# A change to a kernel

A Trainium2 kernel in raw Bass. Each change is traced through the code before it is run; then its result is given, and at the end why.

## The inputs

From the reference program:

~~~python
kernel_name = 'mk_gnn_preln_d1_gnn_r32_bf7e59'
~~~

The reference program's inputs, by name, type and shape:

~~~text
x: float32 [3125, 128]
src: int32 [103125]
dst: int32 [103125]
L0_gnn_Wq: float32 [2, 128, 128]
L0_gnn_bq: float32 [2, 128]
L0_gnn_Wk: float32 [2, 128, 128]
L0_gnn_bk: float32 [2, 128]
L0_gnn_Wv: float32 [2, 128, 128]
L0_gnn_bv: float32 [2, 128]
L0_gnn_Wo: float32 [2, 128, 128]
L0_gnn_bo: float32 [2, 128]
L0_gnn_Wpos: float32 [2, 128, 128]
L0_gnn_bpos: float32 [2, 128]
L0_gnn_Wdeg: float32 [2, 1, 128]
L0_gnn_bdeg: float32 [2, 128]
L0_gnn_ln1_g: float32 [2, 128]
L0_gnn_ln1_b: float32 [2, 128]
L0_gnn_ln2_g: float32 [2, 128]
L0_gnn_ln2_b: float32 [2, 128]
L0_gnn_W1: float32 [2, 128, 512]
L0_gnn_b1: float32 [2, 512]
L0_gnn_W2: float32 [2, 512, 128]
L0_gnn_b2: float32 [2, 128]
~~~

## The kernel

This version passes the check below. Parts that the changes do not touch are left out, as marked.

~~~python
from contextlib import ExitStack
import numpy as np
import concourse.bass as bass
from concourse import mybir
F32 = mybir.dt.float32
BF16 = mybir.dt.bfloat16
I32 = mybir.dt.int32
U32 = mybir.dt.uint32
U8 = mybir.dt.uint8
ALU = mybir.AluOpType
ACT = mybir.ActivationFunctionType
AX = mybir.AxisListType.X
ENG = mybir.EngineType
P = 128
N, D, H, L, FF = 3125, 128, 8, 2, 512
HD = D // H
E = 103125
BLOCKS = -(-N // P)
NP = BLOCKS * P
TAIL = N - (BLOCKS - 1) * P
TILES = -(-E // P)
G = 4
RING = 4
STEPS = TILES - 1 + BLOCKS
ROUNDS = -(-STEPS // (G * RING))
GROUPS = ROUNDS * RING
STEPS_P = GROUPS * G
PADS = STEPS_P - STEPS
TILES_P = STEPS_P - (BLOCKS - 1)
SC = -(-(STEPS_P + G * RING) // P)
TC = -(-TILES_P // P)
FC = FF // P
STEP_CONSTS = 6
CONSTS = 15
KV = 2 * D
AGG = D + H
CB = 4
CHUNK_SIZES = (2, 4, 4, 4, 4, 4, 3)
CHUNKS = [(sum(CHUNK_SIZES[:c]), size) for c, size in enumerate(CHUNK_SIZES)]
NCH = len(CHUNKS)
LO = 64
HI = NP // LO
POOL_ROUNDS = 3
LAG_LN2, LAG_W1, LAG_W2, LAG_LN1, LAG_QKV, LAG_Q = 1, 1, 2, 2, 3, 4
HT = 52
HSTEPS = -(-TILES // HT)
HE = HSTEPS * HT
W_POS, W_QKV, W_O, W_1, W_2 = 0, D, 4 * D, 5 * D, 5 * D + FF
W_COLS = W_2 + FC * D
V_G1, V_B1, V_G2, V_B2, V_POS, V_DEG, V_FF = range(W_COLS, W_COLS + 7)
W_ALL = V_FF + FC
R_QKV, R_O, R_2 = 0, 3 * D, 4 * D
R_ALL = 5 * D
def slots(post, pre):
    return range(0 if post is not None else LAG_LN1, NCH + (LAG_Q if pre is not None else LAG_W2))
def turn_numbers():
    numbers = {}
    for phase in range(L + 1):
        post, pre = (phase - 1 if phase else None), (phase if phase < L else None)
        for i in slots(post, pre):
            for l, which, lag in ((post, "out", 0), (post, "ln2", LAG_LN2), (pre, "ln1", LAG_LN1)):
                if l is not None and 0 <= i - lag < NCH:
                    numbers[l, which, i - lag] = len(numbers)
    return numbers
TURN = turn_numbers()
def given(g, low, high=GROUPS * L * G):
    return not isinstance(g, int) or low <= g < high
def build(nc, x_in, src_flat, src_tiles, dst_tiles, dst_last, weights, rows, wdeg_in, out):
    with ExitStack() as ctx:
        def sb(name, shape, dt=F32):
            return ctx.enter_context(nc.sbuf_tensor(name, shape, dt))
        def sem(name):
            return ctx.enter_context(nc.semaphore(name))
        bank = [ctx.enter_context(nc.psum_tensor(f"bank{i}", [P, 512], F32)) for i in range(8)]
        kv_table = [nc.dram_tensor(f"kv_table{l}", [NP, KV], F32, kind="Internal").ap() for l in range(L)]
        iota_free = sb("iota_free", [P, P])
        ones = sb("ones", [P, P])
        ident = sb("ident", [P, P])
        ident_bf = sb("ident_bf", [P, P], BF16)
        eps = sb("eps", [P, 1])
        zeros = sb("zeros", [P, BLOCKS * H])
        valid = sb("valid", [LO, HI])
        w = [sb(f"w{l}", [P, W_ALL]) for l in range(L)]
        row = [sb(f"row{l}", [P, R_ALL]) for l in range(L)]
# ... lines 85 to 100 left out
        minus_half = sb("minus_half", [P, CB])
# ... lines 102 to 104 left out
        degrow = sb("degrow", [1, NP])
        rel = sb("rel", [P, SC * P])
        srcidx = sb("srcidx", [P, SC * P], U32)
        blockrow = sb("blockrow", [1, SC * P], I32)
        idx = sb("idx", [P, RING, G], U32)
        kvr = sb("kvr", [P, RING, G, KV])
        onehot = sb("onehot", [P, RING, G, P])
        onehotT = sb("onehotT", [P, 2, G, P], BF16)
        prod = sb("prod", [P, G, D])
        att = sb("att", [P, 2, G * H])
        attc = sb("attc", [P, 2, G * H])
        attnan = sb("attnan", [P, 2, G * H], U8)
        msg = sb("msg", [P, 2, G, AGG])
        last_i = sb("last_i", [P, TC], I32)
        last_f = sb("last_f", [P, TC])
        thr = sb("thr", [P, BLOCKS - 1])
        blockno = sb("blockno", [P, BLOCKS - 1])
        before = sb("before", [P, BLOCKS - 1, TC])
        count = sb("count", [P, BLOCKS - 1])
        first = sb("first", [P, BLOCKS - 1])
        stepno = sb("stepno", [P, SC])
# ... lines 126 to 155 left out
        s_w = sem("s_w")
        s_const = sem("s_const")
# ... lines 158 to 196 left out
        s_xn1 = sem("s_xn1")
# ... lines 198 to 220 left out
        s_bo = sem("s_bo")
# ... lines 222 to 224 left out
        s_idx = [sem(f"s_idx{r}") for r in range(RING)]
        s_kv = [sem(f"s_kv{r}") for r in range(RING)]
        s_seen = sem("s_seen")
        s_oh = sem("s_oh")
        s_ohT_ps = sem("s_ohT_ps")
        s_ohT = sem("s_ohT")
        s_qe = sem("s_qe")
        s_prod = sem("s_prod")
        s_att = sem("s_att")
        s_clip = sem("s_clip")
        s_attc = sem("s_attc")
        s_ex = sem("s_ex")
        s_msg = sem("s_msg")
        s_agg_ps = sem("s_agg_ps")
        s_agg = sem("s_agg")
        def chunk_cols(c):
            b0, nb = CHUNKS[c]
            return slice(b0 * P, (b0 + nb) * P)
        def chunk_bank(i, c):
            return bank[i][:, 0:CHUNKS[c][1] * D].rearrange("p (b c) -> p b c", c=D)
        def chunk_blocks(t, c):
            b0, nb = CHUNKS[c]
            return t[:, b0:b0 + nb, :]
        def blocks_by(c):
            return CHUNKS[c][0] + CHUNKS[c][1]
        def project_bank(l, b):
            return bank[4 + b % 4 if l == 0 else 6 + b % 2]
        def pos_bank(l, c):
            return bank[2 + c % 2 if l == 0 else 4]
        def agg_bank(r, j):
            return bank[4 + 2 * (r % 2) + j // 2][:, j % 2 * AGG:(j % 2 + 1) * AGG]
        def read_blocks(engine, g):
            return nc.values_load_multi_w_load_instructions(blockrow[0:1, bass.ds(g * G, G)], engines=(engine,), min_val=0, max_val=BLOCKS - 1,
                                                             skip_runtime_bounds_check_because="a count of the blocks after the first")[1]
        program = ctx.enter_context(nc.Block())
        @program.sync
        def _(sp):
            sp.dma_start(last_i[:], dst_last).then_inc(s_last, 16)
            sp.dma_start(src_nat, src_flat).then_inc(s_src, 16)
            sp.dma_start(x0[:], x_in.rearrange("(b p) c -> p b c", p=P)).then_inc(s_x, 16)
            for l in range(L):
                sp.dma_start(w[l][:], weights[l]).then_inc(s_w, 16)
                sp.dma_start(row[l][:], rows[l:l + 1, :].broadcast_to([P, R_ALL])).then_inc(s_w, 16)
            sp.dma_start(wdeg[:], wdeg_in).then_inc(s_w, 16)
            sp.wait_ge(s_blockT, 1)
            sp.dma_start(blockrow[0:1, :].rearrange("a (c i) -> a c i", i=P), blockT[:].rearrange("c (a i) -> c a i", a=1)).then_inc(s_blockrow, 16)
# ... lines 271 to 284 left out
        def _(pool):
            def iota(t, pattern, base, per_partition=0):
                pool.iota(t[:], pattern, base=base, channel_multiplier=per_partition, allow_small_or_imprecise_dtypes=True).then_inc(s_const, 1)
            iota(thr, [[P, BLOCKS - 1]], P)
            iota(blockno, [[1, BLOCKS - 1]], 1)
            iota(stepno, [[P, SC]], 0, 1)
            pool.memset(ones[:], 1.0).then_inc(s_const, 1)
            pool.memset(ident[:], 0.0).then_inc(s_const, 1)
            pool.wait_ge(s_const, 5)
            pool.affine_select(out=ident[:], in_=ident[:], compare_op=ALU.not_equal, fill=1.0, base=0, pattern=[[-1, P]], channel_multiplier=1).then_inc(s_const, 1)
            for t, value in ((ident_bf, 0.0), (valid, 1.0), (eps, 1e-5), (zeros, 0.0), (minus_half, -0.5)):
                pool.memset(t[:], value).then_inc(s_const, 1)
            iota(digit, [[1, LO], [0, HT]], 0)
            iota(iota_free, [[1, P]], 0)
            pool.wait_ge(s_const, 11)
            pool.affine_select(out=ident_bf[:], in_=ident_bf[:], compare_op=ALU.not_equal, fill=1.0, base=0, pattern=[[-1, P]], channel_multiplier=1).then_inc(s_const, 1)
            pool.affine_select(out=valid[:], in_=valid[:], compare_op=ALU.is_ge, fill=0.0, base=N - 1, pattern=[[-LO, HI]], channel_multiplier=-1).then_inc(s_const, 1)
            pool.wait_ge(s_tileno, 1)
            for rows_of, tiles in ((step_dst, dst_tiles), (step_src, src_tiles)):
                for c in range(SC):
                    pool.indirect_dma_start(rows_of[:, c * P:(c + 1) * P], None, tiles, bass.IndirectOffsetOnAxis(ap=tileno[:, c:c + 1], axis=0)).then_inc(s_rows, 16)
            pool.wait_ge(s_rows, 16 * 2 * SC)
            pool.tensor_copy(step_dst_f, step_dst).then_inc(s_rows_f, 1)
            pool.tensor_copy(step_src_f, step_src).then_inc(s_rows_f, 1)
            pool.wait_ge(s_rows_f, 1)
            pool.wait_ge(s_block128, 1)
            by_step = step_dst_f.rearrange("p (c e) -> p c e", e=P)
            pool.tensor_tensor(by_step, by_step, block128[:].unsqueeze(2).broadcast_to([P, SC, P]), ALU.subtract).then_inc(s_rows_f, 1)
            def rstd_chunk(norm, c, s_var, var, s_done):
                b0, nb = CHUNKS[c]
                pool.wait_ge(s_var, var)
                pool.tensor_scalar(var_eps[:, norm - 1, b0:b0 + nb], mv[:, b0:b0 + nb, 1], 1e-5, None, ALU.add).then_inc(s_var_eps, 1)
                eps_added[0] += 1
                pool.wait_ge(s_var_eps, eps_added[0])
                pool.tensor_tensor(rstd[:, b0:b0 + nb], var_eps[:, norm - 1, b0:b0 + nb], minus_half[:, 0:nb], ALU.pow).then_inc(s_done, 1)
            def residual(l, c):
                pool.wait_ge(s_xn2, l * BLOCKS + blocks_by(c))
                xc = chunk_blocks(x, c)
                pool.tensor_tensor(xc, xc, row[l][:, R_2:R_2 + D].unsqueeze(1).broadcast_to([P, CHUNKS[c][1], D]), ALU.add).then_inc(s_b2, 1)
                if l == L - 1:
                    pool.wait_ge(s_b2, l * NCH + c + 1)
                    pool.tensor_tensor(xc, xc, chunk_blocks(x0, c), ALU.add).then_inc(s_x0, 1)
            def gather_round(l, staged, pads=0):
                for r in range(RING):
                    pool.wait_ge(s_idx[r], staged)
                    pool.sem_inc(s_seen, 1)
                    for j in range(G - (pads if r == RING - 1 else 0)):
                        pool.indirect_dma_start(kvr[:, r, j, :], None, kv_table[l], bass.IndirectOffsetOnAxis(ap=idx[:, r, j:j + 1], axis=0)).then_inc(s_kv[r], 16)
            eps_added = [0]
            for l in range(L):
                pool.wait_ge(s_table, 16 * NCH * (l + 1))
                with pool.Fori(0, (ROUNDS - 1) // POOL_ROUNDS) as it:
                    for u in range(POOL_ROUNDS):
                        gather_round(l, it * POOL_ROUNDS + (l * ROUNDS + u + 1))
                gather_round(l, (l + 1) * ROUNDS, pads=PADS)
                pool.wait_ge(s_xn1, (l + 1) * BLOCKS)
                pool.tensor_tensor(x[:], x[:], row[l][:, R_O:R_O + D].unsqueeze(1).broadcast_to([P, BLOCKS, D]), ALU.add).then_inc(s_bo, 1)
                for i in slots(l, l + 1 if l + 1 < L else None):
                    if 0 <= i - LAG_LN2 < NCH:
                        residual(l, i - LAG_LN2)
                    if l + 1 < L and 0 <= i - LAG_LN1 < NCH:
                        rstd_chunk(1, i - LAG_LN1, s_var1, (l + 1) * BLOCKS + blocks_by(i - LAG_LN1), s_rstd1)
                    if i < NCH:
                        rstd_chunk(2, i, s_var2, l * BLOCKS + blocks_by(i), s_rstd2)
        @program.tensor
        def _(pe):
            pe.wait_ge(s_const, STEP_CONSTS)
            pe.wait_ge(s_count, 1)
            pe.matmul(bank[0][:, 0:BLOCKS - 1], ones[:], count[:], start=True, stop=True).then_inc(s_first_ps, 1)
            pe.wait_ge(s_block, 1)
            pe.transpose(bank[1][0:SC, 0:P], block[:], ident[:]).then_inc(s_blockT_ps, 1)
            pe.wait_ge(s_const, CONSTS)
            def hist_step(k, buf, start=False, stop=False):
                pe.wait_ge(s_hist_oh, k + 1)
                for t in range(HT):
                    mm = pe.matmul(bank[2][0:LO, 0:HI], oh_low[:, buf, :, t], oh_high[:, buf, :, t], start=start and t == 0, stop=stop and t == HT - 1)
                mm.then_inc(s_hist_mm, 1)
            def turn_rows(which, k):
                rows_f = (step_dst_f, step_src_f)[which]
                for c in range(k * CB, min(SC, (k + 1) * CB)):
                    mm = pe.transpose(bank[4 + 2 * which + k][:, c % CB * P:(c % CB + 1) * P], rows_f[:, c * P:(c + 1) * P], ident[:])
                mm.then_inc(s_rowsT_ps, 1)
            def hist_pairs(low_pair, high_pair):
                with pe.Fori(low_pair, high_pair) as i:
                    hist_step(2 * i + 1, 1)
                    hist_step(2 * i + 2, 0)
# ... lines 371 to 379 left out
            pe.wait_ge(s_deg, 1)
            pe.transpose(bank[2][0:HI, 0:LO], deg[:], ident[0:LO, 0:LO]).then_inc(s_degT_ps, 1)
            pe.wait_ge(s_degsum, 1)
            pe.matmul(bank[3][:, 0:1], ones[0:LO, :], degsum[:], start=True, stop=True).then_inc(s_degsum_ps, 1)
            def turn(l, which, c):
                if which == "out":
                    pe.wait_ge(s_norm, l * NCH + c + 1)
                elif which == "ln1":
                    pe.wait_ge(s_xn1, l * BLOCKS + blocks_by(c))
                else:
                    pe.wait_ge(s_xn2, l * BLOCKS + blocks_by(c))
                t = TURN[l, which, c]
                if t >= 2:
                    pe.wait_ge(s_xnT, t - 1)
                b0, nb = CHUNKS[c]
                for b in range(nb):
                    mm = pe.transpose(bank[t % 2][:, b * P:(b + 1) * P], xn[:, b0 + b, :], ident[:])
                mm.then_inc(s_tp, 1)
            def pos(l, c):
                pe.wait_ge(s_xnT, TURN[l, "ln1", c] + 1)
# ... lines 400 to 405 left out
                if l >= 1 and c + LAG_LN1 - LAG_W1 < NCH:
                    pe.wait_ge(s_gelu, ((l - 1) * NCH + c + LAG_LN1 - LAG_W1 + 1) * FC - 1)
                o = pos_bank(l, c)[:, 0:CHUNKS[c][1] * P]
                pe.matmul(o, w[l][:, W_POS:W_POS + D], xnT[:, chunk_cols(c)], start=True, stop=False)
                pe.matmul(o, wdeg[0:1, l, :], degrow[0:1, chunk_cols(c)], start=False, stop=True).then_inc(s_xp_ps, 1)
            def project(l, c):
                pe.wait_ge(s_xpT, l * NCH + c + 1)
                b0, nb = CHUNKS[c]
                banks = 4 if l == 0 else 2
                for b in range(b0, b0 + nb):
                    if b >= banks:
                        pe.wait_ge(s_qkv, l * BLOCKS + b - banks + 1)
                    pe.matmul(project_bank(l, b)[:, 0:3 * D], xnT[:, b * P:(b + 1) * P], w[l][:, W_QKV:W_QKV + 3 * D], start=True, stop=True).then_inc(s_qkv_ps, 1)
            def edge_turn(l, g, r):
                n = l * GROUPS + g
                pe.wait_ge(s_oh, n + 1)
                view = onehot[:, r, :, :].bitcast(BF16).rearrange("p j (n two) -> p j n two", two=2)
                for j in range(G):
                    mm = pe.transpose(bank[r % 2][:].bitcast(BF16)[:, j * P:(j + 1) * P], view[:, j, :, 1], ident_bf[:])
                mm.then_inc(s_ohT_ps, 1)
            def edge_q(l, g, r, blocks):
                n = l * GROUPS + g
                pe.wait_ge(s_ohT, n + 1)
                for j in range(G):
                    for part in range(3):
                        mm = pe.matmul(bank[2 + r % 2][:, j * D:(j + 1) * D], onehotT[:, r % 2, j, :],
                                       qp[:, bass.ds(blocks[j], 1), part, :].rearrange("p a c -> p (a c)"), start=part == 0, stop=part == 2)
                mm.then_inc(s_qe, 1)
            def edge_sum(l, g, r):
                n = l * GROUPS + g
                pe.wait_ge(s_msg, n + 1)
                for j in range(G):
                    mm = pe.matmul(agg_bank(r, j), onehot[:, r, j, :], msg[:, r % 2, j, :], start=True, stop=True)
                mm.then_inc(s_agg_ps, 1)
            def edge_iteration(l, g, r):
                if given(g, 0, GROUPS - 1):
                    edge_q(l, g + 1, (r + 1) % RING, read_blocks(ENG.PE, g + 1))
                if given(g, 1):
                    edge_sum(l, g - 1, (r - 1) % RING)
                if given(g, 0, GROUPS - 2):
                    edge_turn(l, g + 2, (r + 2) % RING)
            def attention_out(l, c):
                pe.wait_ge(s_xnT, TURN[l, "out", c] + 1)
                if c >= 1:
                    pe.wait_ge(s_o, l * NCH + c)
                b0, nb = CHUNKS[c]
                for b in range(nb):
                    mm = pe.matmul(bank[2][:, b * D:(b + 1) * D], xnT[:, (b0 + b) * P:(b0 + b + 1) * P], w[l][:, W_O:W_O + D], start=True, stop=True)
                mm.then_inc(s_o_ps, 1)
            def hidden(l, c):
                pe.wait_ge(s_xnT, TURN[l, "ln2", c] + 1)
                for f in range(FC):
                    if c >= 1 or f >= 2:
                        pe.wait_ge(s_gelu, (l * NCH + c) * FC + f - 1)
                    if l + 1 < L and f == 0 and c + LAG_W1 - LAG_LN1 - 1 >= 0:
                        pe.wait_ge(s_xpT, (l + 1) * NCH + c + LAG_W1 - LAG_LN1)
                    pe.matmul(bank[4 + f % 2][:, 0:CHUNKS[c][1] * P], w[l][:, W_1 + f * P:W_1 + (f + 1) * P], xnT[:, chunk_cols(c)], start=True, stop=True).then_inc(s_ff1, 1)
            def ff_out(l, c):
                pe.wait_ge(s_gelu, (l * NCH + c + 1) * FC)
                if c >= 1:
                    pe.wait_ge(s_y, l * NCH + c)
                for b in range(CHUNKS[c][1]):
                    for f in range(FC):
                        mm = pe.matmul(bank[3][:, b * D:(b + 1) * D], hT[:, c % 2, f, b * P:(b + 1) * P], w[l][:, W_2 + f * D:W_2 + (f + 1) * D], start=f == 0, stop=f == FC - 1)
                mm.then_inc(s_y_ps, 1)
            def dense(post, pre):
                if post is None:
                    turn(pre, "ln1", 0)
                    for c in range(NCH + 1):
                        if c + 1 < NCH:
                            turn(pre, "ln1", c + 1)
                        if c < NCH:
                            pos(pre, c)
                        if c >= 1:
                            project(pre, c - 1)
                    return
                for i in slots(post, pre):
                    if post is not None and i < NCH:
                        turn(post, "out", i)
                    if post is not None and 0 <= i - LAG_W2 < NCH:
                        ff_out(post, i - LAG_W2)
                    if post is not None and 0 <= i - LAG_LN2 < NCH:
                        turn(post, "ln2", i - LAG_LN2)
                    if post is not None and i < NCH:
                        attention_out(post, i)
                    if post is not None and 0 <= i - LAG_W1 < NCH:
                        hidden(post, i - LAG_W1)
                    if pre is not None and 0 <= i - LAG_LN1 < NCH:
                        turn(pre, "ln1", i - LAG_LN1)
                    if pre is not None and 0 <= i - LAG_QKV < NCH:
                        project(pre, i - LAG_QKV)
                    if pre is not None and 0 <= i - LAG_LN1 < NCH:
                        pos(pre, i - LAG_LN1)
            pe.wait_ge(s_w, 16 * (2 * L + 1))
            pe.wait_ge(s_rowsT, 4)
            pe.wait_ge(s_blockrow, 16)
# ... lines 502 to 517 left out
        def _(act):
            def root_var(s_var, count):
                act.wait_ge(s_var, count)
                act.activation(std[:], mv[:, :, 1], ACT.Sqrt, bias=eps[:]).then_inc(s_std, 1)
            act.wait_ge(s_digits_i, 1)
            act.copy(low, low_i).then_inc(s_digits, 1)
            act.wait_ge(s_digits_i, 2)
            act.copy(high, high_i).then_inc(s_digits, 1)
            act.wait_ge(s_const, CONSTS)
            act.wait_ge(s_x, 16)
            for b in range(BLOCKS):
# ... lines 529 to 540 left out
            for which, table in enumerate((rel, srcidx)):
                for k in range(2):
                    act.wait_ge(s_rowsT_ps, 2 * which + k + 1)
                    cols = slice(k * CB * P, min(SC, (k + 1) * CB) * P)
                    act.copy(table[:, cols], bank[4 + 2 * which + k][:, 0:cols.stop - cols.start]).then_inc(s_rowsT, 1)
            act.wait_ge(s_rowsT, 4)
            act.copy(rel[:, STEPS_P:STEPS_P + G * RING], rel[:, 0:G * RING]).then_inc(s_rowsT, 1)
            act.copy(srcidx[:, STEPS_P:STEPS_P + G * RING], srcidx[:, 0:G * RING]).then_inc(s_rowsT, 1)
            act.wait_ge(s_shift, 2)
            for b in range(BLOCKS):
                act.activation(xn[:, b, :], x[:, b, :], ACT.Identity, bias=shift[:, b:b + 1], scale=rstd[:, b:b + 1]).then_inc(s_xn1, 1)
            act.wait_ge(s_degsum_ps, 1)
            act.activation(degstd[:], bank[3][:, 0:1], ACT.Sqrt, scale=1.0 / (N - 1)).then_inc(s_degstd, 1)
            def untranspose(l, which, c, gain=None, shift=None):
                t = TURN[l, which, c]
                act.wait_ge(s_tp, t + 1)
                source = bank[t % 2][:, 0:CHUNKS[c][1] * P]
                if gain is None:
                    act.copy(xnT[:, chunk_cols(c)], source).then_inc(s_xnT, 1)
                else:
                    act.activation(xnT[:, chunk_cols(c)], source, ACT.Identity, bias=w[l][:, shift:shift + 1], scale=w[l][:, gain:gain + 1]).then_inc(s_xnT, 1)
            def q_first(l, c):
                act.wait_ge(s_qkv, l * BLOCKS + CHUNKS[c][0] + CHUNKS[c][1])
                act.copy(chunk_blocks(qp[:, :, 0, :], c), chunk_blocks(qkv[:, :, 0:D], c)).then_inc(s_q1, 1)
            def q_second(l, c):
                act.wait_ge(s_r1, l * NCH + c + 1)
                act.copy(chunk_blocks(qp[:, :, 1, :], c), qres[:, c % 2, 0:CHUNKS[c][1], :]).then_inc(s_q2, 1)
            def edge_copy(l, g, r):
                n = l * GROUPS + g
                act.wait_ge(s_ohT_ps, n + 1)
                act.copy(onehotT[:, r % 2, :, :].rearrange("p j e -> p (j e)"), bank[r % 2][:].bitcast(BF16)[:, 0:G * P]).then_inc(s_ohT, 1)
            def edge_exp(l, g, r):
                n = l * GROUPS + g
                act.wait_ge(s_attc, n + 1)
                act.activation(msg[:, r % 2, :, D:AGG], attc[:, r % 2, :].rearrange("p (j h) -> p j h", h=H), ACT.Exp).then_inc(s_ex, 1)
            def edge_iteration(l, g, r):
                edge_exp(l, g, r)
                if given(g, 0, GROUPS - 2):
                    edge_copy(l, g + 2, (r + 2) % RING)
            def gelu(l, c):
                for f in range(FC):
                    act.wait_ge(s_ff1, (l * NCH + c) * FC + f + 1)
                    if c >= 2:
                        act.wait_ge(s_y_ps, l * NCH + c - 1)
                    n = CHUNKS[c][1] * P
                    act.activation(hT[:, c % 2, f, 0:n], bank[4 + f % 2][:, 0:n], ACT.Gelu, bias=w[l][:, V_FF + f:V_FF + f + 1]).then_inc(s_gelu, 1)
            def dense(post, pre):
                if post is None:
                    untranspose(pre, "ln1", 0, V_G1, V_B1)
                    for c in range(NCH + LAG_Q - LAG_LN1):
                        if c + 1 < NCH:
                            untranspose(pre, "ln1", c + 1, V_G1, V_B1)
                        if c >= LAG_Q - LAG_LN1:
                            q_first(pre, c - (LAG_Q - LAG_LN1))
                            q_second(pre, c - (LAG_Q - LAG_LN1))
                    return
                for i in slots(post, pre):
                    if pre is not None and 0 <= i - LAG_Q < NCH:
                        q_first(pre, i - LAG_Q)
                        q_second(pre, i - LAG_Q)
                    if post is not None and i < NCH:
                        untranspose(post, "out", i)
                    if post is not None and 0 <= i - LAG_LN2 < NCH:
                        untranspose(post, "ln2", i - LAG_LN2, V_G2, V_B2)
                    if post is not None and 0 <= i - LAG_W1 < NCH:
                        gelu(post, i - LAG_W1)
                    if pre is not None and 0 <= i - LAG_LN1 < NCH:
                        untranspose(pre, "ln1", i - LAG_LN1, V_G1, V_B1)
            act.wait_ge(s_w, 16 * (2 * L + 1))
            dense(None, 0)
            for l in range(L):
                act.wait_ge(s_loop_att, l + 1)
                act.activation(agg[:, :, D:AGG], loop_att[:].rearrange("p (b h) -> p b h", h=H), ACT.Exp).then_inc(s_loop_ex, 1)
                edge_copy(l, 0, 0)
                edge_copy(l, 1, 1)
# ... lines 616 to 624 left out
        def _(dve):
            links = [0]
            def link(instruction):
                links[0] += 1
                instruction.then_inc(s_chain, 1)
                dve.wait_ge(s_chain, links[0])
            dve.wait_ge(s_last, 16)
            link(dve.tensor_copy(last_f[:], last_i[:]))
            dve.wait_ge(s_const, STEP_CONSTS)
            link(dve.tensor_tensor(before[:], last_f[:].unsqueeze(1).broadcast_to([P, BLOCKS - 1, TC]), thr[:].unsqueeze(2).broadcast_to([P, BLOCKS - 1, TC]), ALU.is_lt))
            dve.tensor_reduce(count[:], before[:], AX, ALU.add).then_inc(s_count, 1)
            dve.wait_ge(s_first_ps, 1)
            link(dve.tensor_tensor(first[:], bank[0][:, 0:BLOCKS - 1], blockno[:], ALU.add))
            link(dve.tensor_tensor(begun[:], first[:].unsqueeze(1).broadcast_to([P, SC, BLOCKS - 1]), stepno[:].unsqueeze(2).broadcast_to([P, SC, BLOCKS - 1]), ALU.is_le))
            dve.tensor_reduce(block[:], begun[:], AX, ALU.add).then_inc(s_block, 1)
            dve.wait_ge(s_block, 1)
            link(dve.tensor_tensor(stepno[:], stepno[:], block[:], ALU.subtract))
# ... lines 642 to 649 left out
            def norm_stats(c, source, s_var):
                b0, nb = CHUNKS[c]
                for b in range(b0, b0 + nb):
                    dve.bn_stats(stats[:, b, :], source[:, b, :]).then_inc(s_stats, 1)
                stats_done[0] += nb
                dve.wait_ge(s_stats, stats_done[0])
                for b in range(b0, b0 + nb):
                    dve.bn_aggr(mv[:, b, :], stats[:, b, :]).then_inc(s_var, 1)
            def normalise(c, s_rstd, chunks, s_done):
                dve.wait_ge(s_rstd, chunks)
                b0, nb = CHUNKS[c]
                for b in range(b0, b0 + nb):
                    dve.tensor_scalar(xn[:, b, :], x[:, b, :], mv[:, b, 0:1], rstd[:, b:b + 1], ALU.subtract, ALU.mult).then_inc(s_done, 1)
            def scale_and_shift(n):
                dve.wait_ge(s_std, n + 1)
                dve.reciprocal(rstd[:], std[:]).then_inc(s_rstd, 1)
                dve.wait_ge(s_rstd, n + 1)
                dve.scalar_tensor_tensor(out=shift[:], in0=mv[:, :, 0], scalar=-1.0, in1=rstd[:], op0=ALU.mult, op1=ALU.mult).then_inc(s_shift, 1)
            def hist_step(k, buf, t0):
                if k >= 2:
                    dve.wait_ge(s_hist_mm, k - 1)
                for oh, values, size in ((oh_low, low, LO), (oh_high, high, HI)):
                    ins = dve.tensor_tensor(oh[:, buf, :, :], digit[:, 0:size, :], values[:, bass.ds(t0, HT)].unsqueeze(1).broadcast_to([P, size, HT]), ALU.is_equal)
                ins.then_inc(s_hist_oh, 1)
            def input_mean():
                dve.wait_ge(s_sums_in, BLOCKS)
                dve.tensor_scalar(shift[:], x_sums[:, 0, :], -1.0 / D, None, ALU.mult).then_inc(s_mean_in, 1)
                dve.tensor_scalar(mv[:, :, 0], x_sums[:, 0, :], 1.0 / D, None, ALU.mult)
            def input_var():
                dve.wait_ge(s_sums_in, 2 * BLOCKS)
                dve.tensor_scalar(mv[:, :, 1], x_sums[:, 1, :], 1.0 / D, None, ALU.mult).then_inc(s_var_in, 1)
            def first_layer_var():
                dve.wait_ge(s_squares, BLOCKS)
                link(dve.tensor_scalar(x_sums[:], x_sums[:], 1.0 / D, None, ALU.mult))
                link(dve.tensor_tensor(shift[:], x_sums[:, 0, :], x_sums[:, 0, :], ALU.mult))
                dve.tensor_copy(mv[:, :, 0], x_sums[:, 0, :])
                dve.tensor_tensor(mv[:, :, 1], x_sums[:, 1, :], shift[:], ALU.subtract).then_inc(s_var1, BLOCKS)
            dve.wait_ge(s_const, CONSTS)
            dve.wait_ge(s_digits, 2)
            for k in range(HSTEPS):
# ... lines 690 to 700 left out
            dve.wait_ge(s_hist_mm, HSTEPS)
            dve.scalar_tensor_tensor(out=deg[:], in0=bank[2][0:LO, 0:HI], scalar=1.0 - (E + N) / N, in1=valid[:], op0=ALU.add, op1=ALU.mult).then_inc(s_deg, 1)
            dve.wait_ge(s_deg, 1)
            link(dve.tensor_tensor(degsq[:], deg[:], deg[:], ALU.mult))
            dve.tensor_reduce(degsum[:], degsq[:], AX, ALU.add).then_inc(s_degsum, 1)
            dve.wait_ge(s_degT_ps, 1)
            dve.tensor_copy(degT[:], bank[2][0:HI, 0:LO]).then_inc(s_degT, 1)
            dve.wait_ge(s_w, 16 * (2 * L + 1))
            dve.wait_ge(s_degstd, 1)
            link(dve.tensor_scalar(degstd[:], degstd[:], 1e-6, None, ALU.add))
            link(dve.reciprocal(degstd[:], degstd[:]))
            dve.tensor_scalar(wdeg[:], wdeg[:], degstd[0:1, :], None, ALU.mult).then_inc(s_wdeg, 1)
            for l in range(L):
                link(dve.tensor_tensor(pos_bias[:, l:l + 1], w[l][:, V_POS:V_POS + 1], w[l][:, V_DEG:V_DEG + 1], ALU.add))
                link(dve.tensor_scalar(w[l][:, W_QKV:W_QKV + D], w[l][:, W_QKV:W_QKV + D], HD ** -0.5, None, ALU.mult))
                link(dve.tensor_scalar(row[l][:, R_QKV:R_QKV + D], row[l][:, R_QKV:R_QKV + D], HD ** -0.5, None, ALU.mult))
            def position(l, c):
                dve.wait_ge(s_xp_ps, l * NCH + c + 1)
                cols = chunk_cols(c)
                dve.scalar_tensor_tensor(out=xnT[:, cols], in0=pos_bank(l, c)[:, 0:CHUNKS[c][1] * P], scalar=pos_bias[:, l:l + 1],
                                         in1=xnT[:, cols], op0=ALU.add, op1=ALU.add).then_inc(s_xpT, 1)
            def qkv_bias(l, c):
                b0, nb = CHUNKS[c]
                for b in range(b0, b0 + nb):
                    dve.wait_ge(s_qkv_ps, l * BLOCKS + b + 1)
                    dve.tensor_tensor(qkv[:, b, :], project_bank(l, b)[:, 0:3 * D], row[l][:, R_QKV:R_QKV + 3 * D], ALU.add).then_inc(s_qkv, 1)
            def q_rest(l, c):
                dve.wait_ge(s_q1, l * NCH + c + 1)
                if l or c >= 2:
                    dve.wait_ge(s_q3, l * NCH + c - 1)
                dve.tensor_tensor(qres[:, c % 2, 0:CHUNKS[c][1], :], chunk_blocks(qkv[:, :, 0:D], c), chunk_blocks(qp[:, :, 0, :], c), ALU.subtract).then_inc(s_r1, 1)
            def q_third(l, c):
                dve.wait_ge(s_q2, l * NCH + c + 1)
                dve.tensor_tensor(chunk_blocks(qp[:, :, 2, :], c), qres[:, c % 2, 0:CHUNKS[c][1], :], chunk_blocks(qp[:, :, 1, :], c), ALU.subtract).then_inc(s_q3, 1)
            def by_head(t):
                return t.rearrange("p b (h d) -> p b h d", d=HD)
            def self_loops(l):
                dve.wait_ge(s_qkv, (l + 1) * BLOCKS)
                link(dve.tensor_tensor(xn[:], qkv[:, :, 0:D], qkv[:, :, D:2 * D], ALU.mult))
                link(dve.tensor_reduce(loop_att[:], xn[:].rearrange("p b (h d) -> p (b h) d", d=HD), AX, ALU.add))
                link(dve.tensor_tensor(loop_nan[:], loop_att[:], loop_att[:], ALU.not_equal))
                link(dve.tensor_scalar(loop_att[:], loop_att[:], -50.0, 50.0, ALU.max, ALU.min))
                dve.copy_predicated(loop_att[:], loop_nan[:], zeros[:]).then_inc(s_loop_att, 1)
                dve.wait_ge(s_loop_ex, l + 1)
                dve.tensor_tensor(by_head(agg[:, :, 0:D]), by_head(qkv[:, :, 2 * D:3 * D]),
                                  agg[:, :, D:AGG].unsqueeze(3).broadcast_to([P, BLOCKS, H, HD]), ALU.mult).then_inc(s_agg0, 1)
                dve.wait_ge(s_agg0, l + 1)
            def attention_norm(l, c):
                b0, nb = CHUNKS[c]
                dve.reciprocal(rsum[:, b0:b0 + nb, :], agg[:, b0:b0 + nb, D:AGG]).then_inc(s_rsum, 1)
                dve.wait_ge(s_rsum, l * NCH + c + 1)
                dve.tensor_tensor(by_head(chunk_blocks(xn, c)), by_head(chunk_blocks(agg[:, :, 0:D], c)),
                                  rsum[:, b0:b0 + nb, :].unsqueeze(3).broadcast_to([P, nb, H, HD]), ALU.mult).then_inc(s_norm, 1)
            def add_to_x(l, c, which, s_product, s_done):
                dve.wait_ge(s_product, l * NCH + c + 1)
                dve.tensor_tensor(chunk_blocks(x, c), chunk_blocks(x, c), chunk_bank(which, c), ALU.add).then_inc(s_done, 1)
            def dense(post, pre):
                if post is not None:
                    attention_norm(post, 0)
                for i in slots(post, pre):
                    if post is not None and 0 <= i - LAG_LN2 < NCH:
                        normalise(i - LAG_LN2, s_rstd2, post * NCH + i - LAG_LN2 + 1, s_xn2)
                    if pre is not None and 0 <= i - LAG_QKV < NCH:
                        position(pre, i - LAG_QKV)
                    if pre is not None and 0 <= i - LAG_Q < NCH:
                        q_rest(pre, i - LAG_Q)
                    if post is not None and i + 1 < NCH:
                        attention_norm(post, i + 1)
                    if pre is not None and 0 <= i - LAG_Q < NCH:
                        q_third(pre, i - LAG_Q)
                    if post is not None and 0 <= i - LAG_W2 < NCH:
                        c = i - LAG_W2
                        if post == L - 1:
                            dve.wait_ge(s_x0, c + 1)
                        else:
                            dve.wait_ge(s_b2, post * NCH + c + 1)
                        add_to_x(post, c, 3, s_y_ps, s_y)
                        if pre is not None:
                            dve.wait_ge(s_y, post * NCH + c + 1)
                            norm_stats(c, x, s_var1)
                    if post is not None and i < NCH:
                        dve.wait_ge(s_bo, post + 1)
                        add_to_x(post, i, 2, s_o_ps, s_o)
                        dve.wait_ge(s_o, post * NCH + i + 1)
                        norm_stats(i, x, s_var2)
                    if post is not None and pre is not None and 0 <= i - LAG_LN1 < NCH:
                        normalise(i - LAG_LN1, s_rstd1, post * NCH + i - LAG_LN1 + 1, s_xn1)
                    if pre is not None and 0 <= i - LAG_QKV < NCH:
                        qkv_bias(pre, i - LAG_QKV)
            def edge_onehot(l, g, r):
                dve.tensor_tensor(onehot[:, r, :, :], iota_free[:].unsqueeze(1).broadcast_to([P, G, P]),
                                  rel[:, bass.ds(g * G, G)].unsqueeze(2).broadcast_to([P, G, P]), ALU.is_equal).then_inc(s_oh, 1)
            def edge_stage(g, r):
                dve.tensor_copy(idx[:, r, :], srcidx[:, bass.ds(g * G, G)]).then_inc(s_idx[r], 1)
            def edge_prod(l, g, r, kv_round):
                n = l * GROUPS + g
                skipped = PADS * l if r == RING - 1 else 0
                if isinstance(g, int) and g == GROUPS - 1:
                    skipped += PADS
                dve.wait_ge(s_kv[r], 16 * G * kv_round - 16 * skipped)
                dve.wait_ge(s_qe, n + 1)
                dve.tensor_tensor(prod[:], kvr[:, r, :, 0:D], bank[2 + r % 2][:].rearrange("p (j c) -> p j c", c=D), ALU.mult).then_inc(s_prod, 1)
            def edge_att(l, g, r):
                n = l * GROUPS + g
                dve.wait_ge(s_prod, n + 1)
                dve.tensor_reduce(att[:, r % 2, :], prod[:].rearrange("p j (h d) -> p (j h) d", d=HD), AX, ALU.add).then_inc(s_att, 1)
            def edge_clip(l, g, r):
                n = l * GROUPS + g
                dve.wait_ge(s_att, n + 1)
                dve.tensor_tensor(attnan[:, r % 2, :], att[:, r % 2, :], att[:, r % 2, :], ALU.not_equal)
                dve.tensor_scalar(attc[:, r % 2, :], att[:, r % 2, :], -50.0, 50.0, ALU.max, ALU.min).then_inc(s_clip, 1)
            def edge_guard(l, g, r):
                dve.copy_predicated(attc[:, r % 2, :], attnan[:, r % 2, :], zeros[:, 0:G * H]).then_inc(s_attc, 1)
            def edge_msg(l, g, r):
                n = l * GROUPS + g
                dve.wait_ge(s_ex, n + 1)
                dve.tensor_tensor(by_head(msg[:, r % 2, :, 0:D]), by_head(kvr[:, r, :, D:KV]),
                                  msg[:, r % 2, :, D:AGG].unsqueeze(3).broadcast_to([P, G, H, HD]), ALU.mult).then_inc(s_msg, 1)
            def edge_add(g, r, j, blocks):
                target = agg[:, bass.ds(blocks[j], 1), :].rearrange("p a c -> p (a c)")
                dve.tensor_tensor(target, target, agg_bank(r, j), ALU.add).then_inc(s_agg, 1)
            def edge_iteration(l, g, r, kv_round):
                n = l * GROUPS + g
                back, older = (r - 1) % RING, (r - 2) % RING
                adds = given(g, 2)
                blocks = read_blocks(ENG.DVE, g - 2) if adds else None
                def add(j):
                    if adds:
                        if j == 0:
                            dve.wait_ge(s_agg_ps, n - 1)
                        else:
                            dve.wait_ge(s_agg, (n - 2) * G + j)
                        edge_add(g - 2, older, j, blocks)
                if given(g, 3):
                    dve.wait_ge(s_agg, (n - 2) * G)
                edge_prod(l, g, r, kv_round)
                add(0)
                if given(g, 1):
                    edge_msg(l, g - 1, back)
                add(1)
                edge_att(l, g, r)
                if given(g, 1):
                    dve.wait_ge(s_msg, n)
                    edge_stage(g - 1 + RING, back)
                add(2)
                edge_clip(l, g, r)
                add(3)
                dve.wait_ge(s_clip, n + 1)
                edge_onehot(l, g + 2, (r + 2) % RING)
                edge_guard(l, g, r)
            dve.wait_ge(s_rowsT, 6)
            for r in range(RING):
                edge_stage(r, r)
            edge_onehot(0, 0, 0)
            edge_onehot(0, 1, 1)
            dense(None, 0)
            for l in range(L):
                self_loops(l)
                for g in range(RING):
                    edge_iteration(l, g, g, l * ROUNDS + 1)
                with dve.Fori(0, (ROUNDS - 2) // 2) as it:
                    for u in (1, 2):
                        for r in range(RING):
                            edge_iteration(l, it * (2 * RING) + (u * RING + r), r, it * 2 + (l * ROUNDS + u + 1))
# ... lines 865 to 868 left out
                for g, blocks in zip((GROUPS - 2, GROUPS - 1), last_blocks):
                    dve.wait_ge(s_agg_ps, l * GROUPS + g + 1)
                    for j in range(G):
                        dve.wait_ge(s_agg, (l * GROUPS + g) * G + j)
                        edge_add(g, g % RING, j, blocks)
                dve.wait_ge(s_msg, (l + 1) * GROUPS)
                edge_stage(GROUPS - 1 + RING, RING - 1)
                dve.wait_ge(s_agg, (l + 1) * STEPS_P)
                dense(l, l + 1 if l + 1 < L else None)
OUT_SHAPE = (N, D)
def kernel(**inputs):
    import concourse.bacc as bacc
    from concourse.bass_utils import run_bass_kernel_spmd
    def get(name):
        return np.asarray(inputs["L0_gnn_" + name])
# ... lines 884 to 902 left out
    args = {k: nc.dram_tensor(k, a.shape, mybir.dt.from_np(a.dtype), kind="ExternalInput").ap() for k, a in arrays.items()}
    out = nc.dram_tensor("out", OUT_SHAPE, F32, kind="ExternalOutput").ap()
# ... lines 905 to 908 left out
~~~

## The check

Each version is built for the chip and then run in the instruction-level simulator with its race detector on. The run must end, and the outputs must be finite and agree with the reference within bounds. A version can fail by a data race, a semaphore race, a deadlock, NaN or inf, wrong values, a read of memory that it has not written, or a refusal by the build. The simulator fills memory that was never written with NaN and refuses most reads of bytes that still belong to an earlier tile.

## Change 1, to the kernel above

~~~diff
--- before.py
+++ after.py
@@ -31,7 +31,7 @@
 TC = -(-TILES_P // P)
 FC = FF // P
 STEP_CONSTS = 6
-CONSTS = 15
+CONSTS = 16
 KV = 2 * D
 AGG = D + H
 CB = 4
@@ -111,9 +111,8 @@
         onehot = sb("onehot", [P, RING, G, P])
         onehotT = sb("onehotT", [P, 2, G, P], BF16)
         prod = sb("prod", [P, G, D])
-        att = sb("att", [P, 2, G * H])
         attc = sb("attc", [P, 2, G * H])
-        attnan = sb("attnan", [P, 2, G * H], U8)
+        inf = sb("inf", [P, 1])
         msg = sb("msg", [P, 2, G, AGG])
         last_i = sb("last_i", [P, TC], I32)
         last_f = sb("last_f", [P, TC])
@@ -231,9 +230,11 @@
         s_qe = sem("s_qe")
         s_prod = sem("s_prod")
         s_att = sem("s_att")
+        s_iota = sem("s_iota")
         s_clip = sem("s_clip")
         s_attc = sem("s_attc")
         s_ex = sem("s_ex")
+        s_den = sem("s_den")
         s_msg = sem("s_msg")
         s_agg_ps = sem("s_agg_ps")
         s_agg = sem("s_agg")
@@ -253,6 +254,9 @@
             return bank[2 + c % 2 if l == 0 else 4]
         def agg_bank(r, j):
             return bank[4 + 2 * (r % 2) + j // 2][:, j % 2 * AGG:(j % 2 + 1) * AGG]
+        att = bank[0][:, 0:G * H]
+        ex = bank[0][:, G * H:2 * G * H]
+        iota_ps = bank[0][:, P:2 * P]
         def read_blocks(engine, g):
             return nc.values_load_multi_w_load_instructions(blockrow[0:1, bass.ds(g * G, G)], engines=(engine,), min_val=0, max_val=BLOCKS - 1,
                                                              skip_runtime_bounds_check_because="a count of the blocks after the first")[1]
@@ -292,11 +296,11 @@
             pool.memset(ident[:], 0.0).then_inc(s_const, 1)
             pool.wait_ge(s_const, 5)
             pool.affine_select(out=ident[:], in_=ident[:], compare_op=ALU.not_equal, fill=1.0, base=0, pattern=[[-1, P]], channel_multiplier=1).then_inc(s_const, 1)
-            for t, value in ((ident_bf, 0.0), (valid, 1.0), (eps, 1e-5), (zeros, 0.0), (minus_half, -0.5)):
+            for t, value in ((ident_bf, 0.0), (valid, 1.0), (eps, 1e-5), (zeros, 0.0), (minus_half, -0.5), (inf, float("inf"))):
                 pool.memset(t[:], value).then_inc(s_const, 1)
             iota(digit, [[1, LO], [0, HT]], 0)
             iota(iota_free, [[1, P]], 0)
-            pool.wait_ge(s_const, 11)
+            pool.wait_ge(s_const, 12)
             pool.affine_select(out=ident_bf[:], in_=ident_bf[:], compare_op=ALU.not_equal, fill=1.0, base=0, pattern=[[-1, P]], channel_multiplier=1).then_inc(s_const, 1)
             pool.affine_select(out=valid[:], in_=valid[:], compare_op=ALU.is_ge, fill=0.0, base=N - 1, pattern=[[-LO, HI]], channel_multiplier=-1).then_inc(s_const, 1)
             pool.wait_ge(s_tileno, 1)
@@ -330,20 +334,27 @@
                     pool.sem_inc(s_seen, 1)
                     for j in range(G - (pads if r == RING - 1 else 0)):
                         pool.indirect_dma_start(kvr[:, r, j, :], None, kv_table[l], bass.IndirectOffsetOnAxis(ap=idx[:, r, j:j + 1], axis=0)).then_inc(s_kv[r], 16)
+            def outbias(l, c):
+                pool.wait_ge(s_xn1, l * BLOCKS + blocks_by(c))
+                xc = chunk_blocks(x, c)
+                pool.tensor_tensor(xc, xc, row[l][:, R_O:R_O + D].unsqueeze(1).broadcast_to([P, CHUNKS[c][1], D]), ALU.add).then_inc(s_bo, 1)
             eps_added = [0]
+            pool.wait_ge(s_w, 16 * (2 * L + 1))
+            for c in range(NCH):
+                outbias(0, c)
             for l in range(L):
                 pool.wait_ge(s_table, 16 * NCH * (l + 1))
                 with pool.Fori(0, (ROUNDS - 1) // POOL_ROUNDS) as it:
                     for u in range(POOL_ROUNDS):
                         gather_round(l, it * POOL_ROUNDS + (l * ROUNDS + u + 1))
                 gather_round(l, (l + 1) * ROUNDS, pads=PADS)
-                pool.wait_ge(s_xn1, (l + 1) * BLOCKS)
-                pool.tensor_tensor(x[:], x[:], row[l][:, R_O:R_O + D].unsqueeze(1).broadcast_to([P, BLOCKS, D]), ALU.add).then_inc(s_bo, 1)
                 for i in slots(l, l + 1 if l + 1 < L else None):
                     if 0 <= i - LAG_LN2 < NCH:
                         residual(l, i - LAG_LN2)
                     if l + 1 < L and 0 <= i - LAG_LN1 < NCH:
                         rstd_chunk(1, i - LAG_LN1, s_var1, (l + 1) * BLOCKS + blocks_by(i - LAG_LN1), s_rstd1)
+                    if l + 1 < L and 0 <= i - LAG_LN1 - 1 < NCH:
+                        outbias(l + 1, i - LAG_LN1 - 1)
                     if i < NCH:
                         rstd_chunk(2, i, s_var2, l * BLOCKS + blocks_by(i), s_rstd2)
         @program.tensor
@@ -419,9 +430,11 @@
             def edge_turn(l, g, r):
                 n = l * GROUPS + g
                 pe.wait_ge(s_oh, n + 1)
+                if given(n, 1):
+                    pe.wait_ge(s_ohT, n)
                 view = onehot[:, r, :, :].bitcast(BF16).rearrange("p j (n two) -> p j n two", two=2)
                 for j in range(G):
-                    mm = pe.transpose(bank[r % 2][:].bitcast(BF16)[:, j * P:(j + 1) * P], view[:, j, :, 1], ident_bf[:])
+                    mm = pe.transpose(bank[1][:].bitcast(BF16)[:, j * P:(j + 1) * P], view[:, j, :, 1], ident_bf[:])
                 mm.then_inc(s_ohT_ps, 1)
             def edge_q(l, g, r, blocks):
                 n = l * GROUPS + g
@@ -434,6 +447,7 @@
             def edge_sum(l, g, r):
                 n = l * GROUPS + g
                 pe.wait_ge(s_msg, n + 1)
+                pe.wait_ge(s_den, n + 1)
                 for j in range(G):
                     mm = pe.matmul(agg_bank(r, j), onehot[:, r, j, :], msg[:, r % 2, j, :], start=True, stop=True)
                 mm.then_inc(s_agg_ps, 1)
@@ -568,11 +582,12 @@
             def edge_copy(l, g, r):
                 n = l * GROUPS + g
                 act.wait_ge(s_ohT_ps, n + 1)
-                act.copy(onehotT[:, r % 2, :, :].rearrange("p j e -> p (j e)"), bank[r % 2][:].bitcast(BF16)[:, 0:G * P]).then_inc(s_ohT, 1)
+                act.copy(onehotT[:, r % 2, :, :].rearrange("p j e -> p (j e)"), bank[1][:].bitcast(BF16)[:, 0:G * P]).then_inc(s_ohT, 1)
             def edge_exp(l, g, r):
                 n = l * GROUPS + g
                 act.wait_ge(s_attc, n + 1)
-                act.activation(msg[:, r % 2, :, D:AGG], attc[:, r % 2, :].rearrange("p (j h) -> p j h", h=H), ACT.Exp).then_inc(s_ex, 1)
+                act.activation(ex, attc[:, r % 2, :], ACT.Exp).then_inc(s_ex, 1)
+                act.activation(msg[:, r % 2, :, D:AGG], attc[:, r % 2, :].rearrange("p (j h) -> p j h", h=H), ACT.Exp).then_inc(s_den, 1)
             def edge_iteration(l, g, r):
                 edge_exp(l, g, r)
                 if given(g, 0, GROUPS - 2):
@@ -736,6 +751,7 @@
                 return t.rearrange("p b (h d) -> p b h d", d=HD)
             def self_loops(l):
                 dve.wait_ge(s_qkv, (l + 1) * BLOCKS)
+                dve.tensor_copy(iota_ps, iota_free[:]).then_inc(s_iota, 1)
                 link(dve.tensor_tensor(xn[:], qkv[:, :, 0:D], qkv[:, :, D:2 * D], ALU.mult))
                 link(dve.tensor_reduce(loop_att[:], xn[:].rearrange("p b (h d) -> p (b h) d", d=HD), AX, ALU.add))
                 link(dve.tensor_tensor(loop_nan[:], loop_att[:], loop_att[:], ALU.not_equal))
@@ -779,7 +795,7 @@
                             dve.wait_ge(s_y, post * NCH + c + 1)
                             norm_stats(c, x, s_var1)
                     if post is not None and i < NCH:
-                        dve.wait_ge(s_bo, post + 1)
+                        dve.wait_ge(s_bo, post * NCH + i + 1)
                         add_to_x(post, i, 2, s_o_ps, s_o)
                         dve.wait_ge(s_o, post * NCH + i + 1)
                         norm_stats(i, x, s_var2)
@@ -787,8 +803,8 @@
                         normalise(i - LAG_LN1, s_rstd1, post * NCH + i - LAG_LN1 + 1, s_xn1)
                     if pre is not None and 0 <= i - LAG_QKV < NCH:
                         qkv_bias(pre, i - LAG_QKV)
-            def edge_onehot(l, g, r):
-                dve.tensor_tensor(onehot[:, r, :, :], iota_free[:].unsqueeze(1).broadcast_to([P, G, P]),
+            def edge_onehot(l, g, r, numbers=iota_ps):
+                dve.tensor_tensor(onehot[:, r, :, :], numbers.unsqueeze(1).broadcast_to([P, G, P]),
                                   rel[:, bass.ds(g * G, G)].unsqueeze(2).broadcast_to([P, G, P]), ALU.is_equal).then_inc(s_oh, 1)
             def edge_stage(g, r):
                 dve.tensor_copy(idx[:, r, :], srcidx[:, bass.ds(g * G, G)]).then_inc(s_idx[r], 1)
@@ -803,19 +819,18 @@
             def edge_att(l, g, r):
                 n = l * GROUPS + g
                 dve.wait_ge(s_prod, n + 1)
-                dve.tensor_reduce(att[:, r % 2, :], prod[:].rearrange("p j (h d) -> p (j h) d", d=HD), AX, ALU.add).then_inc(s_att, 1)
+                dve.tensor_reduce(att, prod[:].rearrange("p j (h d) -> p (j h) d", d=HD), AX, ALU.add).then_inc(s_att, 1)
             def edge_clip(l, g, r):
                 n = l * GROUPS + g
                 dve.wait_ge(s_att, n + 1)
-                dve.tensor_tensor(attnan[:, r % 2, :], att[:, r % 2, :], att[:, r % 2, :], ALU.not_equal)
-                dve.tensor_scalar(attc[:, r % 2, :], att[:, r % 2, :], -50.0, 50.0, ALU.max, ALU.min).then_inc(s_clip, 1)
+                dve.tensor_scalar(attc[:, r % 2, :], att, -50.0, 50.0, ALU.max, ALU.min).then_inc(s_clip, 1)
             def edge_guard(l, g, r):
-                dve.copy_predicated(attc[:, r % 2, :], attnan[:, r % 2, :], zeros[:, 0:G * H]).then_inc(s_attc, 1)
+                dve.scalar_tensor_tensor(out=attc[:, r % 2, :], in0=att, scalar=inf[:], in1=attc[:, r % 2, :], op0=ALU.is_le, op1=ALU.mult).then_inc(s_attc, 1)
             def edge_msg(l, g, r):
                 n = l * GROUPS + g
                 dve.wait_ge(s_ex, n + 1)
                 dve.tensor_tensor(by_head(msg[:, r % 2, :, 0:D]), by_head(kvr[:, r, :, D:KV]),
-                                  msg[:, r % 2, :, D:AGG].unsqueeze(3).broadcast_to([P, G, H, HD]), ALU.mult).then_inc(s_msg, 1)
+                                  ex.rearrange("p (j h) -> p j h", h=H).unsqueeze(3).broadcast_to([P, G, H, HD]), ALU.mult).then_inc(s_msg, 1)
             def edge_add(g, r, j, blocks):
                 target = agg[:, bass.ds(blocks[j], 1), :].rearrange("p a c -> p (a c)")
                 dve.tensor_tensor(target, target, agg_bank(r, j), ALU.add).then_inc(s_agg, 1)
@@ -851,8 +866,8 @@
             dve.wait_ge(s_rowsT, 6)
             for r in range(RING):
                 edge_stage(r, r)
-            edge_onehot(0, 0, 0)
-            edge_onehot(0, 1, 1)
+            edge_onehot(0, 0, 0, iota_free[:])
+            edge_onehot(0, 1, 1, iota_free[:])
             dense(None, 0)
             for l in range(L):
                 self_loops(l)
~~~

### Trace

1. The hunks, in order.
- `CONSTS` 15 to 16: waits on `s_const` by PE, ACT, DVE.
- SBUF `att` and `attnan` removed; `inf` [P,1] added.
- Semaphores `s_iota`, `s_den` added.
- `att`, `ex`, `iota_ps` become views of PSUM `bank[0]`: columns 0:32, 32:64, 128:256 (G*H = 32).
- Pool: one more memset (`inf`); `wait_ge(s_const, 11)` becomes 12.
- Pool: `outbias(l, c)` per chunk on `x`, waits `s_xn1`, increments `s_bo`; layer 0 before the gathers, layer 1 inside the slot loop; the whole-tensor add and its `s_xn1` wait are removed.
- PE `edge_turn`: new wait `s_ohT >= n`; transposes always into `bank[1]`.
- PE `edge_sum`: new wait on `s_den`.
- ACT `edge_copy` reads `bank[1]`; `edge_exp` writes `ex` in bank 0 (`s_ex`), then `msg[..., D:AGG]` (`s_den`).
- DVE `self_loops`: copy `iota_free` to `iota_ps`, increments `s_iota`.
- DVE `s_bo` wait becomes `post * NCH + i + 1`.
- DVE `edge_onehot` reads `iota_ps` by default; `edge_att`, `edge_clip`, `edge_guard`, `edge_msg` use the bank 0 views; the first two onehots read `iota_free`.

2. `s_const` count. Three iotas, `ones`, `ident`: 5. The affine select: 6 = `STEP_CONSTS`. Six memsets: 7 to 12, `inf` last. Two iotas: 13, 14. Two selects: 15, 16 = `CONSTS`. The wait for 12 covers the memsets of `ident_bf` and `valid`, as 11 did with five memsets. `dve.wait_ge(s_const, CONSTS)` puts `inf` before its first read.

3. `outbias` and `s_bo`. Layer 0: chunks end at blocks 2, 6, 10, 14, 18, 22, 25. ACT's `activation(xn[:, b, :], x[:, b, :], ...)` increments `s_xn1` once per block, so each chunk of `x` is read before Pool adds to it. `row` is covered by `wait_ge(s_w, 80)`. DVE later scales `row[l][:, R_QKV:R_QKV + D]`, columns 0:128; Pool reads 384:512, a disjoint range. `s_bo` reaches 7.
Layer 1: `slots(0, 1)` is `range(0, 11)`; `outbias(1, i - 3)` runs for i = 3..9, chunks 0..6, so `s_bo` reaches 14. It waits `s_xn1 >= 25 + blocks_by(c)`, given by DVE `normalise(c, s_rstd1, ...)` at slot c+2, which needs Pool's `rstd_chunk(1, c)` at slot c+2, issued earlier. No cycle. DVE's wait `post * 7 + i + 1` gives 1..7 and 8..14, matching. For l = 1 the guard `l + 1 < L` is false. Whether the left-out DVE lines 690 to 700 or ACT lines 529 to 540 read `x` after `s_xn1` cannot be seen.

4. `bank[1]` single-buffered. `edge_turn` for n waits `s_ohT >= n`, meaning copy n-1 has finished reading bank 1; `edge_copy` n waits `s_ohT_ps >= n + 1`. For n = 0, `given(0, 1)` is false and no wait is needed. `given`'s default upper limit is GROUPS*L*G, far above any n. Counts: TILES = 806, STEPS = 830, ROUNDS = 52, GROUPS = 208. For l = 1, g = 0: n = 208, and layer 0 makes 2 + 206 copies = 208, so the wait is met. ACT order exp(g), copy(g+2) needs PE turn(g+2), which needs copy(g+1) from the previous iteration. No deadlock.

5. `msg` and `s_den`. `edge_sum` n now waits for both writers of `msg[:, r % 2]`. Does exp n+2 overwrite columns D:AGG before `edge_sum` n reads them? Exp n+2 waits `s_attc >= n + 3`, from `edge_guard` at the end of DVE iteration n+2. From g = 2 on, that iteration's `add(0)` waits `s_agg_ps >= n + 1`, the completion of `edge_sum` n; before g = 0 and 1 of layer 1 DVE has already passed `dve.wait_ge(s_agg_ps, l * GROUPS + g + 1)` at the end of layer 0. Those waits close it. `attc[:, r % 2]` is rewritten by clip n+2; the second exp n is complete through `s_den`, `edge_sum` n and the same `s_agg_ps` waits.

6. Bank 0 between ACT and DVE. The Trainium skill, PSUM — Partial Sum Buffer, states that two engines touching one bank and quadrant at once collide even at different columns, so time must be traced, not addresses. ACT writes `ex` for n after `s_attc >= n + 1`. DVE iteration n+1 runs: `edge_prod` (bank 2 or 3), `add(0)` (banks 4 to 7), `edge_msg` n, which waits `s_ex >= n + 1` and reads `ex`, then `edge_att`, `edge_clip`, `edge_onehot`, `edge_guard`, all after that wait. Exp n+1 waits for guard n+1, the last DVE instruction of the iteration. The reads of `ex` are confirmed by `wait_ge(s_msg, n)`, and clip by `wait_ge(s_clip, n + 1)`. The onehot read of bank 0 is issued before guard on the same FIFO queue, with no wait of its own. For g = 0 of layer 1, ACT's last bank 0 reads are the `untranspose` calls, behind `s_xpT` and `s_qkv`. Each new DVE operand set has one PSUM tensor input: `att` with SBUF `attc`, `ex` with SBUF `kvr`, `iota_ps` with SBUF `rel`. Writes are fp32.

7. `iota_ps` against PE's use of bank 0. `turn` writes `bank[t % 2]` in the dense phases, columns 0:512 or fewer, covering 128:256. `self_loops(l)` rewrites `iota_ps` after `s_qkv >= (l + 1) * 25`. The last `project` follows the last ln1 turn through `s_xpT`, so PE's writes and ACT's reads are finished. At the end of layer 0, `edge_onehot(l, g + 2, ...)` has no guard: g = 206, 207 build the onehots of the next layer from `iota_ps` before `turn(0, "out", 0)`, which waits `s_norm`, behind `wait_ge(s_agg, ...)` on DVE. The first two onehots run before any copy exists and correctly read `iota_free`.

8. The copy into `iota_ps` and its first read. Writer: `dve.tensor_copy(iota_ps, iota_free[:]).then_inc(s_iota, 1)`. Reader: `edge_onehot(0, 2, 2)` in iteration g = 0, same engine. The diff adds no `wait_ge(s_iota, ...)`, and the name is new, so no left-out line holds one. Is the read ordered another way? The Trainium skill, VectorE: DVE Perf Modes, warns that a same-engine read after write is unsafe between consecutive ops, and states that one intervening DVE op removes the hazard. The copy is followed by `link(...)` four times, each a wait on the completion of a later DVE instruction, then `wait_ge(s_loop_ex)`, `wait_ge(s_agg0)`, and the waits on `s_prod`, `s_att`, `s_clip`. The queue is strict FIFO and DVE waits for later instructions of its own to complete before the read, so the copy has landed.

9. `att` single-buffered. `edge_att` n+1 overwrites `att`, last read by guard n. Between them DVE waits `s_ex >= n + 1` in `edge_msg`, and that exp waited `s_attc >= n + 1`, guard's completion. At a layer's g = 0 there is no `edge_msg`, but `s_msg >= (l + 1) * GROUPS` stands before it. Guard's read of `attc` follows `wait_ge(s_clip, n + 1)`.

10. Values. Guard computes `(att <= inf) * attc`: 1 times the clipped value for any finite or infinite `att`. For the padded steps of group 207 (PADS = 2) `kvr` holds finite rows from the earlier round. `inf` is only a comparand and reaches no output. Whether the memset or the scalar read of an infinite value is refused, the Trainium skill does not say.

11. Weighing. No step reached a certain fault. The riskiest new access is ACT's write of `ex` into bank 0 beside DVE's traffic there; `act.wait_ge(s_attc, n + 1)` on one side and `dve.wait_ge(s_ex, n + 1)` on the other close it. Next come the unwaited `s_iota`, covered by the `link` waits, and the infinite constant. The version should pass; a race report on bank 0 is the likeliest alternative.

Verdict before the run: it passes the check (chance of passing: 66 in 100).

### Result

The version produced NaN or inf.

~~~text
NonfiniteError: inf has 128 nonfinite elements, 100%
~~~

## Trying a fix

Step 10 of the trace left open whether an infinite constant is refused. The message names the tensor `inf`; its 128 elements are the [P, 1] tile, 100% because the Pool memset puts `float("inf")` in each. The value must be finite.

~~~diff
--- before.py
+++ after.py
@@ -297,5 +297,5 @@
             pool.wait_ge(s_const, 5)
             pool.affine_select(out=ident[:], in_=ident[:], compare_op=ALU.not_equal, fill=1.0, base=0, pattern=[[-1, P]], channel_multiplier=1).then_inc(s_const, 1)
-            for t, value in ((ident_bf, 0.0), (valid, 1.0), (eps, 1e-5), (zeros, 0.0), (minus_half, -0.5), (inf, float("inf"))):
+            for t, value in ((ident_bf, 0.0), (valid, 1.0), (eps, 1e-5), (zeros, 0.0), (minus_half, -0.5), (inf, float(np.finfo(np.float32).max))):
                 pool.memset(t[:], value).then_inc(s_const, 1)
             iota(digit, [[1, LO], [0, HT]], 0)
~~~

The tile now holds the largest fp32 number, so it is finite, and every finite `att` still compares true and keeps its clipped value. An `att` of plus infinity would now give 0 instead of 50, which finite inputs of ordinary size should not reach. Counts and space stay as they are. The early stop may have hidden a race on bank 0 or on `x`, but the traced waits argue against one. Chance of passing: 84 in 100.

The patched version passed the check.

The run confirms that a finite comparand satisfies the check; nothing was run on a chip. The patch only quiets the finiteness check: for every finite `att` the guard computes what it computed with infinity. It adds no ordering, and the rest of the change stays. It gives up one case: `att` of plus infinity now yields 0, not the clipped 50, while minus infinity still yields -50. The name `inf` no longer fits the value. NaN `att` is not shown to be handled.

## Why change 1 failed

The deciding rule comes from the message: the simulator refuses a non-finite tensor on the way, even one that is only compared against. The message does not say whether the memset or the first read in `edge_guard` was stopped.

Before the change, `attnan` came from `att != att` and `copy_predicated` wrote `zeros`, so the guard needed no infinite operand. For NaN `att` the product guard gives 0 times the clip of NaN, which no run shows.

The trace in hindsight. Step 10 reached the place and dismissed it: "`inf` is only a comparand and reaches no output." It assumed that finiteness matters on outputs only, and left the refusal of an infinite memset or read as an open question. The check lists "NaN or inf" as a failure apart from wrong values, and `edge_guard`'s read of the tile that the memset fills is executed on every schedule. Step 11 is false where it says "No step reached a certain fault": it named this certain event last among its risks, behind possible races, and expected a pass. Step 10 also skipped NaN `att`, the one case the guard exists for.

The counts recount: `s_const` 12 and 16, `s_bo` 7 and 14, TILES 806, STEPS 830, ROUNDS 52, GROUPS 208, PADS 2. The other risks named, ACT's write of `ex` in bank 0 and the unwaited `s_iota`, remain in the patched version, which passed.

To carry over. When a change adds a constant tensor filled with inf or NaN and an instruction that runs reads it as a float, even only as a comparand, count it as a failure of this simulator's finiteness check on every schedule, and rank it above races that are only possible.
